# A change to a kernel

A Trainium2 kernel in Tile for eight cores. Each change is traced through the code before it is run; then its result is given, and at the end why.

## The inputs

From the reference program:

~~~python
kernel_name = 'mk_adj_resnorm_d2_adj_r2_282e44'
~~~

The reference program's inputs, by name, type and shape, before any split over the cores:

~~~text
x: bfloat16 [8, 1024, 128]
adj: bfloat16 [1024, 1024]
L0_gnn_W1: bfloat16 [128, 256]
L0_gnn_W2: bfloat16 [256, 512]
L0_gnn_W3: bfloat16 [512, 128]
L1_gnn_Wg0: bfloat16 [128, 128]
L1_gnn_bg0: bfloat16 [128]
L1_gnn_Wg1: bfloat16 [128, 128]
L1_gnn_bg1: bfloat16 [128]
L1_gnn_Wih: bfloat16 [4, 512, 128]
L1_gnn_Whh: bfloat16 [4, 512, 128]
L1_gnn_bih: bfloat16 [4, 512]
L1_gnn_bhh: bfloat16 [4, 512]
~~~

## The kernel

This version passes the check below.

~~~python
import concourse.bass as bass
import concourse.tile as tile
from concourse import mybir
from concourse.replica_groups import get_cc_xor_peer_info
BF = mybir.dt.bfloat16
F32 = mybir.dt.float32
ACT = mybir.ActivationFunctionType
ALU = mybir.AluOpType
P = 128
EPS = 1e-5
CHUNKS = ((0, 3), (384, 3), (768, 2))
GATES = (1, 0, 3, 2)
def input_shard_spec():
    return {"x": (("core_a", "core_b", "hbm"), None, None)}
def kernel(tc, ins, outs):
    nc = tc.nc
    out = outs[0]
    x, adj = ins["x"], ins["adj"]
    with (
        tc.tile_pool(name="const", bufs=1) as const,
        tc.tile_pool(name="work", bufs=2) as work,
        tc.tile_pool(name="cell", bufs=4) as cell,
        tc.tile_pool(name="psum", bufs=2, space=bass.MemoryType.PSUM) as psum,
    ):
        def mm():
            return psum.tile([P, 512], F32, tag="mm", name="mm", bufs=2)
        def big():
            return psum.tile([P, 4, 256], F32, tag="big", name="big", bufs=3)
        xs = const.tile([P, 8, P], BF, name="xs")
        for hf in range(2):
            nc.scalar.dma_start(
                out=xs[:, hf * 4:hf * 4 + 4, :], in_=x[0, hf * 512:hf * 512 + 512].rearrange("(t p) f -> p t f", p=P)
            )
        at = const.tile([P, 8, 1024], BF, name="at")
        wt = const.tile([P, 8, 1024], BF, name="wt")
        for nt in range(8):
            nc.sync.dma_start_transpose(
                out=at[:, :, nt * P:(nt + 1) * P], in_=adj[nt * P:(nt + 1) * P, :]
            )
        w1 = const.tile([P, 256], BF, name="w1")
        nc.scalar.dma_start(out=w1[:], in_=ins["L0_gnn_W1"][:, :])
        w2 = const.tile([P, 2, 512], BF, name="w2")
        nc.sync.dma_start(out=w2[:], in_=ins["L0_gnn_W2"].rearrange("(k p) h -> p k h", p=P))
        w3 = const.tile([P, 4, P], BF, name="w3")
        nc.sync.dma_start(out=w3[:], in_=ins["L0_gnn_W3"].rearrange("(k p) h -> p k h", p=P))
        xr = const.tile([P, 8, P], BF, name="xr")
        for lo, k in CHUNKS:
            nc.sync.dma_start(
                out=xr[:, lo // P:lo // P + k, :], in_=x[0, lo:lo + k * P].rearrange("(j q) f -> j q f", q=k)
            )
        wg = []
        bg = []
        for l in range(2):
            t = const.tile([P, P], BF, name=f"wg{l}")
            nc.sync.dma_start(out=t[:], in_=ins[f"L1_gnn_Wg{l}"][:, :])
            wg.append(t)
            t = const.tile([P, P], BF, name=f"bgt{l}")
            nc.sync.dma_start(
                out=t[:], in_=ins[f"L1_gnn_bg{l}"].rearrange("(o h) -> o h", o=1).to_broadcast([P, P])
            )
            bg.append(t)
        wihT = const.tile([P, 1, 2048], BF, name="wihT")
        whhT = const.tile([P, 1, 1536], BF, name="whhT")
        nc.sync.dma_start_transpose(out=wihT[:], in_=ins["L1_gnn_Wih"].rearrange("s g h -> (s g) h"))
        nc.sync.dma_start_transpose(out=whhT[:], in_=ins["L1_gnn_Whh"][1:4].rearrange("s g h -> (s g) h"))
        bias = const.tile([P, 2048], BF, name="bias")
        nc.gpsimd.memset(bias[:], 0.0)
        nc.sync.dma_start(out=bias[0:1, :], in_=ins["L1_gnn_bih"].rearrange("(o s) g -> o (s g)", o=1))
        nc.sync.dma_start(out=bias[1:2, :], in_=ins["L1_gnn_bhh"].rearrange("(o s) g -> o (s g)", o=1))
        ones = const.tile([P, 256], BF, name="ones")
        nc.vector.memset(ones[:], 1.0)
        epst = const.tile([P, 1], F32, name="epst")
        nc.vector.memset(epst[:], EPS)
        mhalf = const.tile([P, 4], F32, name="mhalf")
        nc.vector.memset(mhalf[:], -0.5)
        ident = const.tile([P, P], BF, name="ident")
        nc.gpsimd.memset(ident[:], 1.0)
        nc.gpsimd.affine_select(
            out=ident[:], in_=ident[:], pattern=[[-1, P]], base=0, channel_multiplier=1,
            compare_op=ALU.is_equal, fill=0.0,
        )
        h1 = const.tile([P, 8, 256], BF, name="h1")
        for nt in range(8):
            ns = slice(nt * P, (nt + 1) * P)
            nc.vector.tensor_tensor(out=wt[:, :, ns], in0=at[:, :, ns], in1=at[:, :, ns], op=ALU.mult)
            ps = mm()
            for mt in range(8):
                nc.tensor.matmul(ps[:, :P], lhsT=xs[:, mt, :], rhs=wt[:, mt, ns], start=mt == 0, stop=mt == 7)
            a1 = work.tile([P, P], BF, name="a1")
            nc.scalar.activation(a1[:], ps[:, :P], ACT.Copy)
            ps = mm()
            nc.tensor.matmul(ps[:, :256], lhsT=a1[:], rhs=w1[:], start=True, stop=True)
            nc.scalar.activation(h1[:, nt, :], ps[:, :256], ACT.Relu)
        s3 = const.tile([P, 8, P], BF, name="s3")
        for nh in range(2):
            ns = slice(nh * 512, nh * 512 + 512)
            a2 = work.tile([P, 2, 512], BF, name="a2")
            for c in range(2):
                pt = big()
                ps = pt.rearrange("p a b -> p (a b)")[:, :512]
                for mt in range(8):
                    nc.tensor.matmul(ps, lhsT=h1[:, mt, c * P:(c + 1) * P], rhs=wt[:, mt, ns], start=mt == 0, stop=mt == 7)
                nc.vector.tensor_copy(out=a2[:, c, :], in_=ps)
            h2 = work.tile([P, 4, 512], BF, name="h2")
            for hc in range(4):
                pt = big()
                ps = pt.rearrange("p a b -> p (a b)")[:, :512]
                for k in range(2):
                    nc.tensor.matmul(ps, lhsT=w2[:, k, hc * P:(hc + 1) * P], rhs=a2[:, k, :], start=k == 0, stop=k == 1)
                if hc % 2:
                    nc.vector.tensor_scalar_max(out=h2[:, hc, :], in0=ps, scalar1=0.0)
                else:
                    nc.scalar.activation(h2[:, hc, :], ps, ACT.Relu)
            ps = mm()
            for q in range(4):
                for k in range(4):
                    nc.tensor.matmul(
                        ps[:, q * P:(q + 1) * P], lhsT=h2[:, k, q * P:(q + 1) * P], rhs=w3[:, k, :],
                        start=k == 0, stop=k == 3,
                    )
            nc.scalar.activation(
                s3[:, nh * 4:nh * 4 + 4, :], ps[:].rearrange("p (a b) -> p a b", a=4), ACT.Copy
            )
        x1 = const.tile([P, 8, P], BF, name="x1")
        x1T = const.tile([P, 1024], BF, name="x1T")
        u0 = const.tile([P, 8, P], BF, name="u0")
        for lo, k in CHUNKS:
            t0 = lo // P
            hi = lo + k * P
            pt = big()
            mv = work.tile([P, 3, 2], F32, name="mv")
            rstd = work.tile([P, 3], F32, name="rstd")
            st = work.tile([P, 3, 6], F32, name="st")
            for q in range(k):
                ps = pt[:, q, :P]
                nc.tensor.matmul(ps, lhsT=ident[:], rhs=xr[:, t0 + q, :], start=True, stop=False)
                for mt in range(8):
                    nc.tensor.matmul(ps, lhsT=wt[:, mt, lo + q:hi:k], rhs=s3[:, mt, :], start=False, stop=mt == 7)
                nc.vector.bn_stats(out=st[:, q, :], in_=ps)
                nc.vector.bn_aggr(out=mv[:, q, :], in_=st[:, q, :])
            nc.scalar.activation(rstd[:, :k], mv[:, :k, 1], ACT.Sqrt, bias=epst[:])
            nc.vector.reciprocal(out=rstd[:, :k], in_=rstd[:, :k])
            tp = psum.tile([P, 3, P], BF, tag="mm", name="tp", bufs=2)
            for q in range(k):
                nc.vector.tensor_scalar(
                    out=x1[:, t0 + q, :], in0=pt[:, q, :P], scalar1=mv[:, q, 0:1], scalar2=rstd[:, q:q + 1],
                    op0=ALU.subtract, op1=ALU.mult,
                )
                nc.tensor.transpose(tp[:, q, :], x1[:, t0 + q, :], ident[:])
            nc.scalar.activation(x1T[:, lo:hi].rearrange("f (j q) -> f q j", q=k), tp[:, :k, :], ACT.Copy)
            ps = mm()
            for q in range(k):
                nt = t0 + q
                nc.tensor.matmul(ps[:, q * P:(q + 1) * P], lhsT=x1T[:, nt * P:(nt + 1) * P], rhs=wg[0][:], start=True, stop=True)
                nc.vector.tensor_tensor(out=u0[:, nt, :], in0=ps[:, q * P:(q + 1) * P], in1=bg[0][:], op=ALU.add)
        h0T = const.tile([P, 1024], BF, name="h0T")
        u1 = const.tile([P, 8, P], BF, name="u1")
        H = const.tile([P, 1024], BF, name="H")
        for nh in range(2):
            ns = slice(nh * 512, nh * 512 + 512)
            pt = big()
            ps = pt.rearrange("p a b -> p (a b)")[:, :512]
            for mt in range(8):
                nc.tensor.matmul(ps, lhsT=u0[:, mt, :], rhs=at[:, mt, ns], start=mt == 0, stop=mt == 7)
            nc.scalar.activation(h0T[:, ns], ps, ACT.Relu)
            ps = mm()
            for q in range(4):
                nt = nh * 4 + q
                nc.tensor.matmul(ps[:, q * P:(q + 1) * P], lhsT=h0T[:, nt * P:(nt + 1) * P], rhs=wg[1][:], start=True, stop=True)
                nc.vector.tensor_tensor(out=u1[:, nt, :], in0=ps[:, q * P:(q + 1) * P], in1=bg[1][:], op=ALU.add)
        for lo, k in CHUNKS:
            n = k * P
            pt = big()
            ps = pt.rearrange("p a b -> p (a b)")[:, :n]
            for mt in range(8):
                nc.tensor.matmul(ps, lhsT=u1[:, mt, :], rhs=at[:, mt, lo:lo + n], start=mt == 0, stop=mt == 7)
            nc.vector.tensor_scalar_max(out=H[:, lo:lo + n], in0=ps, scalar1=0.0)
        def step(p, t, w0, nw, state):
            pt = big()
            slots = (1, 2, 3) if t == 0 else (0, 1, 2, 3)
            first = p * w0 + t
            xin = H[:, first:first + p * (nw - 1) + 1:p]
            for s in slots:
                gi = GATES[s]
                col = (p - 1) * 512 + gi * P
                start = s % 2 == 0 or s == slots[0]
                nc.tensor.matmul(pt[:, s, :nw], lhsT=bias[:, col:col + P], rhs=ones[:, :nw], start=start, stop=False, skip_group_check=True)
                nc.tensor.matmul(pt[:, s, :nw], lhsT=wihT[:, 0, col:col + P], rhs=xin, start=False, stop=t == 0, skip_group_check=True)
            if t:
                for s in slots:
                    col = (p - 2) * 512 + GATES[s] * P
                    nc.tensor.matmul(pt[:, s, :nw], lhsT=whhT[:, 0, col:col + P], rhs=state["h"], start=False, stop=True, skip_group_check=True)
            sg = cell.tile([P, 3, 256], BF, name="sg")
            gg = cell.tile([P, 256], BF, name="gg")
            lo = slots[0]
            nc.scalar.activation(sg[:, lo:3, :nw], pt[:, lo:3, :nw], ACT.Sigmoid)
            nc.scalar.activation(gg[:, :nw], pt[:, 3, :nw], ACT.Tanh)
            c = cell.tile([P, 256], BF, name="c")
            if t == 0:
                nc.vector.tensor_tensor(out=c[:, :nw], in0=sg[:, 1, :nw], in1=gg[:, :nw], op=ALU.mult)
            else:
                fc = cell.tile([P, 256], BF, name="fc")
                nc.vector.tensor_tensor(out=fc[:, :nw], in0=sg[:, 0, :nw], in1=state["c"], op=ALU.mult)
                ig = cell.tile([P, 256], BF, name="ig")
                nc.vector.tensor_tensor(out=ig[:, :nw], in0=sg[:, 1, :nw], in1=gg[:, :nw], op=ALU.mult)
                nc.vector.tensor_tensor(out=c[:, :nw], in0=fc[:, :nw], in1=ig[:, :nw], op=ALU.add)
            tc_ = cell.tile([P, 256], BF, name="tc_")
            nc.scalar.activation(tc_[:, :nw], c[:, :nw], ACT.Tanh)
            if t == p - 1:
                nc.vector.tensor_tensor(out=xin, in0=sg[:, 2, :nw], in1=tc_[:, :nw], op=ALU.mult)
            else:
                h = cell.tile([P, 256], BF, name="h")
                nc.vector.tensor_tensor(out=h[:, :nw], in0=sg[:, 2, :nw], in1=tc_[:, :nw], op=ALU.mult)
                state["h"] = h[:, :nw]
                state["c"] = c[:, :nw]
        for q in range(4):
            step(1, 0, q * 256, 256, {})
        for p in (2, 3, 4):
            states = [{} for _ in CHUNKS]
            for t in range(p):
                for (lo, k), state in zip(CHUNKS, states):
                    step(p, t, lo // p, k * P // p, state)
        mine = const.tile([P, 8, P], BF, name="mine")
        every = const.tile([P, 8, 8, P], BF, name="every")
        with tc.collective(replica_groups=[list(range(8))], shared_outs=[every[:]], sems=3) as cc:
            for ci, (lo, k) in enumerate(CHUNKS):
                t0 = lo // P
                hi = lo + k * P
                tp = psum.tile([P, 3, P], BF, tag="mm", name="tp", bufs=2)
                for q in range(k):
                    nc.tensor.transpose(tp[:, q, :], H[:, lo + q:hi:k], ident[:])
                y = work.tile([P, 3, P], F32, name="y")
                nc.vector.tensor_tensor(out=y[:, :k, :], in0=tp[:, :k, :], in1=x1[:, t0:t0 + k, :], op=ALU.add)
                mv = work.tile([P, 3, 2], F32, name="mv2")
                st = work.tile([P, 3, 6], F32, name="st2")
                rstd = work.tile([P, 3], F32, name="rstd2")
                for q in range(k):
                    nc.vector.bn_stats(out=st[:, q, :], in_=y[:, q, :])
                    nc.vector.bn_aggr(out=mv[:, q, :], in_=st[:, q, :])
                nc.vector.tensor_scalar_add(out=rstd[:, :k], in0=mv[:, :k, 1], scalar1=EPS)
                nc.gpsimd.tensor_tensor(out=rstd[:, :k], in0=rstd[:, :k], in1=mhalf[:, :k], op=ALU.pow)
                for q in range(k):
                    nc.vector.tensor_scalar(
                        out=mine[:, t0 + q, :], in0=y[:, q, :], scalar1=mv[:, q, 0:1], scalar2=rstd[:, q:q + 1],
                        op0=ALU.subtract, op1=ALU.mult,
                    )
                sl = slice(t0, t0 + k)
                for arm in tc.SwitchCoreId([mybir.EngineType.Pool, mybir.EngineType.SP]):
                    r = arm.logical % 8
                    if r == 0:
                        nc.sync.dma_start(
                            out=out[0, lo:hi].rearrange("(j q) f -> j q f", q=k), in_=mine[:, sl, :]
                        )
                        if ci == 0:
                            cc.wait_entry_barrier(synchronizes=[every[:]])
                        cc.wait_inc(cc.sems[ci], 80, acquire=[every[:]])
                        nc.sync.dma_start(
                            out=out[1:8, lo:hi].rearrange("r (j q) f -> j r q f", q=k), in_=every[:, 1:8, sl, :]
                        )
                    else:
                        peer = get_cc_xor_peer_info(arm.logical, r, node_id_4=arm.node_id_4)
                        cc.remote_dma(
                            every[:, r, sl, :], mine[:, sl, :], remote_sem=cc.sems[ci], pid=peer.peer_pid,
                            routing_id=peer.peer_routing_id, dma_engine_mask=peer.peer_dma_mask,
                        )
~~~

## The check

Each version is built for the chip and then run in the instruction-level simulator with its race detector on. The run must end, and the outputs must be finite and agree with the reference within bounds. A version can fail by a data race, a semaphore race, a deadlock, NaN or inf, wrong values, a read of memory that it has not written, or a refusal by the build. The simulator fills memory that was never written with NaN and refuses most reads of bytes that still belong to an earlier tile. Tile gives a tile its slot at its first write; tiles of one tag take their slots in the order in which the code first writes them, while other ready work may be reordered; a deadlock over slots is found when the kernel is built.

## Change 1, to the kernel above

~~~diff
--- before.py
+++ after.py
@@ -6,9 +6,10 @@
 F32 = mybir.dt.float32
 ACT = mybir.ActivationFunctionType
 ALU = mybir.AluOpType
+PSUM = bass.MemoryType.PSUM
 P = 128
 EPS = 1e-5
-CHUNKS = ((0, 3), (384, 3), (768, 2))
+STREAMS = ((0, 384), (384, 768), (768, 1024))
 GATES = (1, 0, 3, 2)
 def input_shard_spec():
     return {"x": (("core_a", "core_b", "hbm"), None, None)}
@@ -20,12 +21,9 @@
         tc.tile_pool(name="const", bufs=1) as const,
         tc.tile_pool(name="work", bufs=2) as work,
         tc.tile_pool(name="cell", bufs=4) as cell,
-        tc.tile_pool(name="psum", bufs=2, space=bass.MemoryType.PSUM) as psum,
     ):
-        def mm():
-            return psum.tile([P, 512], F32, tag="mm", name="mm", bufs=2)
-        def big():
-            return psum.tile([P, 4, 256], F32, tag="big", name="big", bufs=3)
+        ones = const.tile([P, 512], BF, name="ones")
+        nc.vector.memset(ones[:], 1.0)
         xs = const.tile([P, 8, P], BF, name="xs")
         for hf in range(2):
             nc.scalar.dma_start(
@@ -43,20 +41,15 @@
         nc.sync.dma_start(out=w2[:], in_=ins["L0_gnn_W2"].rearrange("(k p) h -> p k h", p=P))
         w3 = const.tile([P, 4, P], BF, name="w3")
         nc.sync.dma_start(out=w3[:], in_=ins["L0_gnn_W3"].rearrange("(k p) h -> p k h", p=P))
-        xr = const.tile([P, 8, P], BF, name="xr")
-        for lo, k in CHUNKS:
-            nc.sync.dma_start(
-                out=xr[:, lo // P:lo // P + k, :], in_=x[0, lo:lo + k * P].rearrange("(j q) f -> j q f", q=k)
-            )
         wg = []
         bg = []
         for l in range(2):
             t = const.tile([P, P], BF, name=f"wg{l}")
             nc.sync.dma_start(out=t[:], in_=ins[f"L1_gnn_Wg{l}"][:, :])
             wg.append(t)
-            t = const.tile([P, P], BF, name=f"bgt{l}")
+            t = const.tile([P, 1, P], BF, name=f"bgt{l}")
             nc.sync.dma_start(
-                out=t[:], in_=ins[f"L1_gnn_bg{l}"].rearrange("(o h) -> o h", o=1).to_broadcast([P, P])
+                out=t[:, 0, :], in_=ins[f"L1_gnn_bg{l}"].rearrange("(o h) -> o h", o=1).to_broadcast([P, P])
             )
             bg.append(t)
         wihT = const.tile([P, 1, 2048], BF, name="wihT")
@@ -67,124 +60,224 @@
         nc.gpsimd.memset(bias[:], 0.0)
         nc.sync.dma_start(out=bias[0:1, :], in_=ins["L1_gnn_bih"].rearrange("(o s) g -> o (s g)", o=1))
         nc.sync.dma_start(out=bias[1:2, :], in_=ins["L1_gnn_bhh"].rearrange("(o s) g -> o (s g)", o=1))
-        ones = const.tile([P, 256], BF, name="ones")
-        nc.vector.memset(ones[:], 1.0)
-        epst = const.tile([P, 1], F32, name="epst")
-        nc.vector.memset(epst[:], EPS)
-        mhalf = const.tile([P, 4], F32, name="mhalf")
+        mhalf = const.tile([P, 8], F32, name="mhalf")
         nc.vector.memset(mhalf[:], -0.5)
+        frac = const.tile([P, 1], BF, name="frac")
+        nc.vector.memset(frac[:], 1.0 / P)
         ident = const.tile([P, P], BF, name="ident")
         nc.gpsimd.memset(ident[:], 1.0)
         nc.gpsimd.affine_select(
             out=ident[:], in_=ident[:], pattern=[[-1, P]], base=0, channel_multiplier=1,
             compare_op=ALU.is_equal, fill=0.0,
         )
-        h1 = const.tile([P, 8, 256], BF, name="h1")
-        for nt in range(8):
-            ns = slice(nt * P, (nt + 1) * P)
-            nc.vector.tensor_tensor(out=wt[:, :, ns], in0=at[:, :, ns], in1=at[:, :, ns], op=ALU.mult)
+        warm = work.tile([P, 1], BF, name="warm")
+        nc.scalar.activation(warm[:], ones[:, 0:1], ACT.Sigmoid)
+        every = const.tile([P, 8, 3, 4, P], BF, name="every")
+        nc.gpsimd.memset(every[:].rearrange("p a b c d -> p (a b c d)"), 0.0)
+        def centered(t, k, name):
+            s = work.tile([P, k], F32, name="s" + name)
+            nc.vector.tensor_reduce(out=s[:], in_=t[:], axis=mybir.AxisListType.X, op=ALU.add, negate=True)
+            nc.vector.tensor_scalar_mul(out=s[:], in0=s[:], scalar1=1.0 / P)
+            c = const.tile([P, k, P], BF, name="c" + name)
+            nc.gpsimd.tensor_tensor(
+                out=c[:], in0=t[:], in1=s[:].rearrange("p (k o) -> p k o", o=1).to_broadcast([P, k, P]), op=ALU.add
+            )
+            return c
+        def rsqrt(var_ps, k, name):
+            r = const.tile([P, k], F32, name=name)
+            nc.vector.tensor_scalar_add(out=r[:], in0=var_ps, scalar1=EPS)
+            nc.gpsimd.tensor_tensor(out=r[:], in0=r[:], in1=mhalf[:, :k], op=ALU.pow)
+            return r
+        x1 = const.tile([P, 9, P], BF, name="x1")
+        H = const.tile([P, 1024], BF, name="H")
+        with tc.tile_pool(name="psg", bufs=4, space=PSUM) as psg:
+            def acc():
+                return psg.tile([P, 512], F32, tag="acc", name="acc")
+            def mm(dt=F32):
+                return psg.tile([P, 512], dt, tag="mm", name="mm")
             ps = mm()
-            for mt in range(8):
-                nc.tensor.matmul(ps[:, :P], lhsT=xs[:, mt, :], rhs=wt[:, mt, ns], start=mt == 0, stop=mt == 7)
-            a1 = work.tile([P, P], BF, name="a1")
-            nc.scalar.activation(a1[:], ps[:, :P], ACT.Copy)
-            ps = mm()
-            nc.tensor.matmul(ps[:, :256], lhsT=a1[:], rhs=w1[:], start=True, stop=True)
-            nc.scalar.activation(h1[:, nt, :], ps[:, :256], ACT.Relu)
-        s3 = const.tile([P, 8, P], BF, name="s3")
-        for nh in range(2):
-            ns = slice(nh * 512, nh * 512 + 512)
-            a2 = work.tile([P, 2, 512], BF, name="a2")
-            for c in range(2):
-                pt = big()
-                ps = pt.rearrange("p a b -> p (a b)")[:, :512]
+            for i in range(10):
+                nc.tensor.matmul(ps[:], lhsT=ones[:, :P], rhs=ones[:], start=True, stop=True)
+            h1 = const.tile([P, 8, 256], BF, name="h1")
+            a2p = [[acc() for nh in range(2)] for c in range(2)]
+            def layer2(i):
+                for nh in range(i // 4 + 1):
+                    hi = min(i + 1, nh * 4 + 4)
+                    for c in range(2):
+                        nc.tensor.matmul(
+                            a2p[c][nh][:, :hi * P - nh * 512], lhsT=h1[:, i, c * P:(c + 1) * P],
+                            rhs=wt[:, i, nh * 512:hi * P], start=i == nh * 4, stop=i == 7, skip_group_check=True,
+                        )
+                    if nh == i // 4:
+                        for mt in range(i):
+                            for c in range(2):
+                                nc.tensor.matmul(
+                                    a2p[c][nh][:, i * P - nh * 512:(i + 1) * P - nh * 512],
+                                    lhsT=h1[:, mt, c * P:(c + 1) * P], rhs=wt[:, mt, i * P:(i + 1) * P],
+                                    start=False, stop=False, skip_group_check=True,
+                                )
+            for nt in range(8):
+                ns = slice(nt * P, (nt + 1) * P)
+                nc.vector.tensor_tensor(out=wt[:, :, ns], in0=at[:, :, ns], in1=at[:, :, ns], op=ALU.mult)
+                ps = mm()
                 for mt in range(8):
-                    nc.tensor.matmul(ps, lhsT=h1[:, mt, c * P:(c + 1) * P], rhs=wt[:, mt, ns], start=mt == 0, stop=mt == 7)
-                nc.vector.tensor_copy(out=a2[:, c, :], in_=ps)
-            h2 = work.tile([P, 4, 512], BF, name="h2")
-            for hc in range(4):
-                pt = big()
-                ps = pt.rearrange("p a b -> p (a b)")[:, :512]
-                for k in range(2):
-                    nc.tensor.matmul(ps, lhsT=w2[:, k, hc * P:(hc + 1) * P], rhs=a2[:, k, :], start=k == 0, stop=k == 1)
-                if hc % 2:
-                    nc.vector.tensor_scalar_max(out=h2[:, hc, :], in0=ps, scalar1=0.0)
+                    nc.tensor.matmul(ps[:, :P], lhsT=xs[:, mt, :], rhs=wt[:, mt, ns], start=mt == 0, stop=mt == 7)
+                a1 = work.tile([P, P], BF, name="a1")
+                nc.scalar.activation(a1[:], ps[:, :P], ACT.Copy)
+                ps = mm()
+                nc.tensor.matmul(ps[:, :256], lhsT=a1[:], rhs=w1[:], start=True, stop=True)
+                nc.scalar.activation(h1[:, nt, :], ps[:, :256], ACT.Relu)
+                layer2(nt)
+            xc = centered(xs, 8, "x")
+            w3c = centered(w3, 4, "w")
+            s3 = const.tile([P, 8, P], BF, name="s3")
+            a2 = const.tile([P, 2, 1024], BF, name="a2")
+            h2 = const.tile([P, 4, 1024], BF, name="h2")
+            yp = [None, None]
+            def evac_relu(eng, out, ps):
+                if eng:
+                    nc.vector.tensor_scalar_max(out=out, in0=ps, scalar1=0.0)
                 else:
-                    nc.scalar.activation(h2[:, hc, :], ps, ACT.Relu)
-            ps = mm()
-            for q in range(4):
-                for k in range(4):
+                    nc.scalar.activation(out, ps, ACT.Relu)
+            def evac(eng, out, ps):
+                if eng:
+                    nc.vector.tensor_copy(out=out, in_=ps)
+                else:
+                    nc.scalar.activation(out, ps, ACT.Copy)
+            def hidden(nh, hcs):
+                ns = slice(nh * 512, nh * 512 + 512)
+                for hc in hcs:
+                    ps = mm()
+                    for k in range(2):
+                        nc.tensor.matmul(ps[:], lhsT=w2[:, k, hc * P:(hc + 1) * P], rhs=a2[:, k, ns], start=k == 0, stop=k == 1)
+                    evac_relu(hc % 2, h2[:, hc, ns], ps[:])
+            def support(nh):
+                ps = mm()
+                for q in range(4):
+                    nt = nh * 4 + q
+                    for k in range(4):
+                        nc.tensor.matmul(
+                            ps[:, q * P:(q + 1) * P], lhsT=h2[:, k, nt * P:(nt + 1) * P], rhs=w3c[:, k, :],
+                            start=k == 0, stop=k == 3,
+                        )
+                for g in range(2):
+                    nt = nh * 4 + g * 2
+                    evac(g, s3[:, nt:nt + 2, :], ps[:, g * 256:g * 256 + 256].rearrange("p (a b) -> p a b", a=2))
+            def aggregate(pt, lhs, w, lo, hi, mts, start=False):
+                for mt in mts:
                     nc.tensor.matmul(
-                        ps[:, q * P:(q + 1) * P], lhsT=h2[:, k, q * P:(q + 1) * P], rhs=w3[:, k, :],
-                        start=k == 0, stop=k == 3,
-                    )
-            nc.scalar.activation(
-                s3[:, nh * 4:nh * 4 + 4, :], ps[:].rearrange("p (a b) -> p a b", a=4), ACT.Copy
-            )
-        x1 = const.tile([P, 8, P], BF, name="x1")
-        x1T = const.tile([P, 1024], BF, name="x1T")
-        u0 = const.tile([P, 8, P], BF, name="u0")
-        for lo, k in CHUNKS:
-            t0 = lo // P
-            hi = lo + k * P
-            pt = big()
-            mv = work.tile([P, 3, 2], F32, name="mv")
-            rstd = work.tile([P, 3], F32, name="rstd")
-            st = work.tile([P, 3, 6], F32, name="st")
-            for q in range(k):
-                ps = pt[:, q, :P]
-                nc.tensor.matmul(ps, lhsT=ident[:], rhs=xr[:, t0 + q, :], start=True, stop=False)
-                for mt in range(8):
-                    nc.tensor.matmul(ps, lhsT=wt[:, mt, lo + q:hi:k], rhs=s3[:, mt, :], start=False, stop=mt == 7)
-                nc.vector.bn_stats(out=st[:, q, :], in_=ps)
-                nc.vector.bn_aggr(out=mv[:, q, :], in_=st[:, q, :])
-            nc.scalar.activation(rstd[:, :k], mv[:, :k, 1], ACT.Sqrt, bias=epst[:])
-            nc.vector.reciprocal(out=rstd[:, :k], in_=rstd[:, :k])
-            tp = psum.tile([P, 3, P], BF, tag="mm", name="tp", bufs=2)
-            for q in range(k):
-                nc.vector.tensor_scalar(
-                    out=x1[:, t0 + q, :], in0=pt[:, q, :P], scalar1=mv[:, q, 0:1], scalar2=rstd[:, q:q + 1],
-                    op0=ALU.subtract, op1=ALU.mult,
+                        pt, lhsT=lhs[:, mt, :], rhs=w[:, mt, lo:hi], start=start and mt == 0, stop=mt == 7,
+                        skip_group_check=True,
+                    )
+            for nh in range(2):
+                for c in range(2):
+                    evac(c, a2[:, c, nh * 512:nh * 512 + 512], a2p[c][nh][:])
+            hidden(0, range(4))
+            hidden(1, range(2))
+            support(0)
+            hidden(1, range(2, 4))
+            for nh in range(2):
+                yp[nh] = acc()
+                for q in range(4):
+                    nc.tensor.matmul(
+                        yp[nh][:, q * P:(q + 1) * P], lhsT=xc[:, nh * 4 + q, :], rhs=ident[:], start=q == 0, stop=False,
+                        skip_group_check=True,
+                    )
+            aggregate(yp[0][:], s3, wt, 0, 512, range(4))
+            support(1)
+            aggregate(yp[1][:], s3, wt, 512, 1024, range(4))
+            yb = const.tile([P, 1024], BF, name="yb")
+            sq = const.tile([P, 1024], BF, name="sq")
+            u0 = const.tile([P, 8, P], BF, name="u0")
+            for lo, hi in ((0, 512), (512, 768), (768, 1024)):
+                pt = yp[lo // 512][:, lo % 512:lo % 512 + hi - lo]
+                aggregate(pt, s3, wt, lo, hi, range(4, 8))
+                nc.scalar.activation(sq[:, lo:hi], pt, ACT.Square)
+                nc.vector.tensor_copy(out=yb[:, lo:hi], in_=pt)
+                k = (hi - lo) // P
+                t0 = lo // P
+                vp = mm()
+                for q in range(k):
+                    nc.tensor.matmul(vp[:, q:q + 1], lhsT=sq[:, lo + q * P:lo + (q + 1) * P], rhs=frac[:], start=True, stop=True)
+                r = rsqrt(vp[:, :k], k, f"r{lo}")
+                ps = mm()
+                for q in range(k):
+                    nc.tensor.matmul(ps[:, q * P:(q + 1) * P], lhsT=yb[:, lo + q * P:lo + (q + 1) * P], rhs=wg[0][:], start=True, stop=True)
+                for q in range(k):
+                    nc.vector.scalar_tensor_tensor(
+                        out=u0[:, t0 + q, :], in0=ps[:, q * P:(q + 1) * P], scalar=r[:, q:q + 1], in1=bg[0][:, 0, :],
+                        op0=ALU.mult, op1=ALU.add,
+                    )
+            h0T = const.tile([P, 1024], BF, name="h0T")
+            u1 = const.tile([P, 8, P], BF, name="u1")
+            hp = [acc(), acc()]
+            for m0, m1 in ((0, 4), (4, 6)):
+                for nh in range(2):
+                    aggregate(hp[nh][:], u0, at, nh * 512, nh * 512 + 512, range(m0, m1), start=m0 == 0)
+            for nh in range(2):
+                ns = slice(nh * 512, nh * 512 + 512)
+                aggregate(hp[nh][:], u0, at, nh * 512, nh * 512 + 512, range(6, 8))
+                for g in range(2):
+                    evac_relu(g, h0T[:, nh * 512 + g * 256:nh * 512 + g * 256 + 256], hp[nh][:, g * 256:g * 256 + 256])
+                ps = mm()
+                for q in range(4):
+                    nt = nh * 4 + q
+                    nc.tensor.matmul(ps[:, q * P:(q + 1) * P], lhsT=h0T[:, nt * P:(nt + 1) * P], rhs=wg[1][:], start=True, stop=True)
+                nc.vector.tensor_tensor(
+                    out=u1[:, nh * 4:nh * 4 + 4, :], in0=ps[:].rearrange("p (a b) -> p a b", a=4),
+                    in1=bg[1][:].to_broadcast([P, 4, P]), op=ALU.add,
                 )
-                nc.tensor.transpose(tp[:, q, :], x1[:, t0 + q, :], ident[:])
-            nc.scalar.activation(x1T[:, lo:hi].rearrange("f (j q) -> f q j", q=k), tp[:, :k, :], ACT.Copy)
-            ps = mm()
-            for q in range(k):
-                nt = t0 + q
-                nc.tensor.matmul(ps[:, q * P:(q + 1) * P], lhsT=x1T[:, nt * P:(nt + 1) * P], rhs=wg[0][:], start=True, stop=True)
-                nc.vector.tensor_tensor(out=u0[:, nt, :], in0=ps[:, q * P:(q + 1) * P], in1=bg[0][:], op=ALU.add)
-        h0T = const.tile([P, 1024], BF, name="h0T")
-        u1 = const.tile([P, 8, P], BF, name="u1")
-        H = const.tile([P, 1024], BF, name="H")
-        for nh in range(2):
-            ns = slice(nh * 512, nh * 512 + 512)
-            pt = big()
-            ps = pt.rearrange("p a b -> p (a b)")[:, :512]
-            for mt in range(8):
-                nc.tensor.matmul(ps, lhsT=u0[:, mt, :], rhs=at[:, mt, ns], start=mt == 0, stop=mt == 7)
-            nc.scalar.activation(h0T[:, ns], ps, ACT.Relu)
-            ps = mm()
-            for q in range(4):
-                nt = nh * 4 + q
-                nc.tensor.matmul(ps[:, q * P:(q + 1) * P], lhsT=h0T[:, nt * P:(nt + 1) * P], rhs=wg[1][:], start=True, stop=True)
-                nc.vector.tensor_tensor(out=u1[:, nt, :], in0=ps[:, q * P:(q + 1) * P], in1=bg[1][:], op=ALU.add)
-        for lo, k in CHUNKS:
-            n = k * P
-            pt = big()
-            ps = pt.rearrange("p a b -> p (a b)")[:, :n]
-            for mt in range(8):
-                nc.tensor.matmul(ps, lhsT=u1[:, mt, :], rhs=at[:, mt, lo:lo + n], start=mt == 0, stop=mt == 7)
-            nc.vector.tensor_scalar_max(out=H[:, lo:lo + n], in0=ps, scalar1=0.0)
-        def step(p, t, w0, nw, state):
-            pt = big()
+            hs = []
+            for lo, hi in STREAMS:
+                pt = acc()
+                hs.append(pt)
+                aggregate(pt[:, :hi - lo], u1, at, lo, hi, range(4), start=True)
+            for pt, (lo, hi) in zip(hs, STREAMS):
+                aggregate(pt[:, :hi - lo], u1, at, lo, hi, range(4, 8))
+                evac_relu(1, H[:, lo:hi], pt[:, :hi - lo])
+            rows = [(slice(half * 512 + r, half * 512 + 512, 4), P) for half in range(2) for r in range(3)]
+            rows += [(slice(lo + 3, hi, 4), (hi - lo) // 4) for lo, hi in STREAMS]
+            vp = mm()
+            for i, (cols, n) in enumerate(rows):
+                nc.tensor.matmul(vp[:n, i:i + 1], lhsT=sq[:, cols], rhs=frac[:], start=True, stop=True)
+            var = const.tile([P, 9], F32, name="var")
+            nc.vector.memset(var[:], 1.0)
+            nc.vector.tensor_scalar_add(out=var[:, :6], in0=vp[:, :6], scalar1=EPS)
+            for i in range(6, 9):
+                n = rows[i][1]
+                nc.vector.tensor_scalar_add(out=var[:n, i:i + 1], in0=vp[:n, i:i + 1], scalar1=EPS)
+            rr = const.tile([P, 9], F32, name="rr")
+            nc.gpsimd.tensor_tensor(out=rr[:], in0=var[:], in1=mhalf[:, 0:1].to_broadcast([P, 9]), op=ALU.pow)
+            for g in range(3):
+                ps = mm()
+                for q in range(3):
+                    cols, n = rows[g * 3 + q]
+                    nc.tensor.matmul(ps[:n, q * P:(q + 1) * P], lhsT=yb[:, cols], rhs=ident[:], start=True, stop=True)
+                if g < 2:
+                    nc.vector.tensor_tensor(
+                        out=x1[:, g * 3:g * 3 + 3, :], in0=ps[:, :384].rearrange("p (a b) -> p a b", a=3),
+                        in1=rr[:, g * 3:g * 3 + 3].rearrange("p (a o) -> p a o", o=1).to_broadcast([P, 3, P]), op=ALU.mult,
+                    )
+                else:
+                    for q in range(3):
+                        n = rows[6 + q][1]
+                        nc.vector.tensor_scalar_mul(
+                            out=x1[:n, 6 + q, :], in0=ps[:n, q * P:(q + 1) * P], scalar1=rr[:n, 6 + q:7 + q]
+                        )
+        def step(pt, p, t, w0, nw, state):
             slots = (1, 2, 3) if t == 0 else (0, 1, 2, 3)
             first = p * w0 + t
             xin = H[:, first:first + p * (nw - 1) + 1:p]
+            lo = slots[0]
+            banks = set()
             for s in slots:
-                gi = GATES[s]
-                col = (p - 1) * 512 + gi * P
-                start = s % 2 == 0 or s == slots[0]
-                nc.tensor.matmul(pt[:, s, :nw], lhsT=bias[:, col:col + P], rhs=ones[:, :nw], start=start, stop=False, skip_group_check=True)
+                col = (p - 1) * 512 + GATES[s] * P
+                bank = s // 2 if p < 3 else 0
+                nc.tensor.matmul(
+                    pt[:, s, :nw], lhsT=bias[:, col:col + P], rhs=ones[:, :nw], start=bank not in banks, stop=False,
+                    skip_group_check=True,
+                )
+                banks.add(bank)
                 nc.tensor.matmul(pt[:, s, :nw], lhsT=wihT[:, 0, col:col + P], rhs=xin, start=False, stop=t == 0, skip_group_check=True)
             if t:
                 for s in slots:
@@ -192,7 +285,6 @@
                     nc.tensor.matmul(pt[:, s, :nw], lhsT=whhT[:, 0, col:col + P], rhs=state["h"], start=False, stop=True, skip_group_check=True)
             sg = cell.tile([P, 3, 256], BF, name="sg")
             gg = cell.tile([P, 256], BF, name="gg")
-            lo = slots[0]
             nc.scalar.activation(sg[:, lo:3, :nw], pt[:, lo:3, :nw], ACT.Sigmoid)
             nc.scalar.activation(gg[:, :nw], pt[:, 3, :nw], ACT.Tanh)
             c = cell.tile([P, 256], BF, name="c")
@@ -213,53 +305,75 @@
                 nc.vector.tensor_tensor(out=h[:, :nw], in0=sg[:, 2, :nw], in1=tc_[:, :nw], op=ALU.mult)
                 state["h"] = h[:, :nw]
                 state["c"] = c[:, :nw]
-        for q in range(4):
-            step(1, 0, q * 256, 256, {})
-        for p in (2, 3, 4):
-            states = [{} for _ in CHUNKS]
-            for t in range(p):
-                for (lo, k), state in zip(CHUNKS, states):
-                    step(p, t, lo // p, k * P // p, state)
-        mine = const.tile([P, 8, P], BF, name="mine")
-        every = const.tile([P, 8, 8, P], BF, name="every")
-        with tc.collective(replica_groups=[list(range(8))], shared_outs=[every[:]], sems=3) as cc:
-            for ci, (lo, k) in enumerate(CHUNKS):
-                t0 = lo // P
-                hi = lo + k * P
-                tp = psum.tile([P, 3, P], BF, tag="mm", name="tp", bufs=2)
-                for q in range(k):
-                    nc.tensor.transpose(tp[:, q, :], H[:, lo + q:hi:k], ident[:])
-                y = work.tile([P, 3, P], F32, name="y")
-                nc.vector.tensor_tensor(out=y[:, :k, :], in0=tp[:, :k, :], in1=x1[:, t0:t0 + k, :], op=ALU.add)
-                mv = work.tile([P, 3, 2], F32, name="mv2")
-                st = work.tile([P, 3, 6], F32, name="st2")
-                rstd = work.tile([P, 3], F32, name="rstd2")
-                for q in range(k):
-                    nc.vector.bn_stats(out=st[:, q, :], in_=y[:, q, :])
-                    nc.vector.bn_aggr(out=mv[:, q, :], in_=st[:, q, :])
-                nc.vector.tensor_scalar_add(out=rstd[:, :k], in0=mv[:, :k, 1], scalar1=EPS)
-                nc.gpsimd.tensor_tensor(out=rstd[:, :k], in0=rstd[:, :k], in1=mhalf[:, :k], op=ALU.pow)
+        def windows(p, lo, hi):
+            return lo // p, hi // p - lo // p
+        with tc.tile_pool(name="psa", bufs=4, space=PSUM, reuse_waits="tile") as psa:
+            for q in range(4):
+                step(psa.tile([P, 4, 256], F32, name="wide"), 1, 0, q * 256, 256, {})
+            states = [{} for _ in STREAMS]
+            for t in range(2):
+                for s, state in zip(STREAMS, states):
+                    step(psa.tile([P, 4, 256], F32, name="wide"), 2, t, *windows(2, *s), state)
+        mine = const.tile([P, 3, 4, P], BF, name="mine")
+        with (
+            tc.tile_pool(name="psb", bufs=6, space=PSUM, reuse_waits="tile") as psb,
+            tc.tile_pool(name="psf", bufs=2, space=PSUM, reuse_waits="tile") as psf,
+            tc.collective(replica_groups=[list(range(8))], shared_outs=[every[:]], sems=5) as cc,
+        ):
+            state = {"first": True}
+            def finish(i, slots, n, cols, dst, rank_dst, store):
+                k = len(slots)
+                ps = psf.tile([P, 3, P], F32, name="fin")
+                st = cell.tile([P, 3, 6], F32, name="st")
+                mv = cell.tile([P, 3, 2], F32, name="mv")
+                r = cell.tile([P, 3], F32, name="rf")
+                for q in range(k):
+                    nc.tensor.matmul(ps[:n, q, :], lhsT=ident[:, :n], rhs=x1[:, slots[q], :], start=True, stop=False)
+                    nc.tensor.matmul(ps[:n, q, :], lhsT=H[:, cols[q]], rhs=ident[:], start=False, stop=True)
+                    nc.vector.bn_stats(out=st[:n, q, :], in_=ps[:n, q, :])
+                    nc.vector.bn_aggr(out=mv[:n, q, :], in_=st[:n, q, :])
+                nc.vector.tensor_scalar_add(out=r[:n, :k], in0=mv[:n, :k, 1], scalar1=EPS)
+                nc.gpsimd.tensor_tensor(out=r[:n, :k], in0=r[:n, :k], in1=mhalf[:n, :k], op=ALU.pow)
                 for q in range(k):
                     nc.vector.tensor_scalar(
-                        out=mine[:, t0 + q, :], in0=y[:, q, :], scalar1=mv[:, q, 0:1], scalar2=rstd[:, q:q + 1],
+                        out=dst[:, q, :], in0=ps[:n, q, :], scalar1=mv[:n, q, 0:1], scalar2=r[:n, q:q + 1],
                         op0=ALU.subtract, op1=ALU.mult,
                     )
-                sl = slice(t0, t0 + k)
-                for arm in tc.SwitchCoreId([mybir.EngineType.Pool, mybir.EngineType.SP]):
-                    r = arm.logical % 8
-                    if r == 0:
-                        nc.sync.dma_start(
-                            out=out[0, lo:hi].rearrange("(j q) f -> j q f", q=k), in_=mine[:, sl, :]
-                        )
-                        if ci == 0:
+                nc.sync.dma_start(out=store(slice(0, 1))[:, 0], in_=dst)
+                for arm in tc.SwitchCoreId([mybir.EngineType.Pool]):
+                    rk = arm.logical % 8
+                    if rk == 0:
+                        if state["first"]:
                             cc.wait_entry_barrier(synchronizes=[every[:]])
-                        cc.wait_inc(cc.sems[ci], 80, acquire=[every[:]])
-                        nc.sync.dma_start(
-                            out=out[1:8, lo:hi].rearrange("r (j q) f -> j r q f", q=k), in_=every[:, 1:8, sl, :]
-                        )
+                        cc.wait_inc(cc.sems[i], 80, acquire=[rank_dst(slice(1, 8))])
                     else:
-                        peer = get_cc_xor_peer_info(arm.logical, r, node_id_4=arm.node_id_4)
+                        peer = get_cc_xor_peer_info(arm.logical, rk, node_id_4=arm.node_id_4)
                         cc.remote_dma(
-                            every[:, r, sl, :], mine[:, sl, :], remote_sem=cc.sems[ci], pid=peer.peer_pid,
+                            rank_dst(rk), dst, remote_sem=cc.sems[i], pid=peer.peer_pid,
                             routing_id=peer.peer_routing_id, dma_engine_mask=peer.peer_dma_mask,
                         )
+                state["first"] = False
+                nc.sync.dma_start(out=store(slice(1, 8)), in_=rank_dst(slice(1, 8)))
+            def finish_half(half):
+                finish(
+                    half, [half * 3 + r for r in range(3)], P,
+                    [slice(half * 512 + r, half * 512 + 512, 4) for r in range(3)],
+                    mine[:, half, 0:3, :], lambda rk: every[:, rk, half, 0:3, :],
+                    lambda rk: out[rk, half * 512:half * 512 + 512].rearrange("r (j q) f -> j r q f", q=4)[:, :, 0:3, :],
+                )
+            def finish_stream(s):
+                lo, hi = STREAMS[s]
+                n = (hi - lo) // 4
+                finish(
+                    2 + s, [6 + s], n, [slice(lo + 3, hi, 4)], mine[:n, s, 3:4, :], lambda rk: every[:n, rk, s, 3:4, :],
+                    lambda rk: out[rk, lo:hi].rearrange("r (j q) f -> j r q f", q=4)[:, :, 3:4, :],
+                )
+            for p in (3, 4):
+                states = [{} for _ in STREAMS]
+                for t in range(p):
+                    for s, st in zip(STREAMS, states):
+                        step(psb.tile([P, 4, P], F32, name="narrow"), p, t, *windows(p, *s), st)
+            for half in range(2):
+                finish_half(half)
+            for s in range(3):
+                finish_stream(s)
~~~

### Trace

1. Hunks in order.
   - Constants: `CHUNKS` becomes `STREAMS` (0–384, 384–768, 768–1024). The single PSUM pool goes, and `ones` moves to the front at 512 wide.
   - Loads: `xr` is dropped, and `bgt` tiles become [P,1,P].
   - Helpers: `mhalf` grows to 8 columns, `frac` is new, and `every` becomes [P,8,3,4,P] with a memset. `centered` and `rsqrt` are new. `x1` becomes [P,9,P].
   - Dense part: pool `psg` has tags `acc` and `mm`, 4 slots each. Layer 2 accumulates incrementally into `a2p`, and the normalisation works on transposed `yp`.
   - Rows: `rows`, `vp`, `var` and `rr` refill `x1` per residue mod 4.
   - Cells: `step` takes `pt` from pools `psa`, then `psb`.
   - Tail: `finish` uses `psf`, five semaphores, and stores outside the switch arms.

2. PSUM space. Each `psg` tile is 512 fp32, one 2 KiB bank, so 4 + 4 = 8 banks. `psa` has 4 tiles of 4 KiB, 8 banks. `psb` has 6 tiles of 2 KiB and `psf` has 2 tiles of 1.5 KiB padded to a bank, again 8. Each set fits exactly.

3. Slots of `acc`. The four `a2p` tiles fill the ring, and their last reads are the `evac` calls, written before `yp[nh] = acc()`. `hp` takes the other two. `hs` needs three: two come from `yp`, last read by the Square and the `yb` copy, and one from `hp`, last read by `evac_relu`. All those readers precede the new writers in the dataflow, so no cycle forms.

4. Does `layer2` lose partial sums through `start`? At i=0, columns 0:128 start and clear the bank's bits. At i=1 the write covers 0:256: 0:128 adds, while 128:256 finds clear bits and overwrites. Then mt=0 adds into 128:256. At i=4, nh=0 adds over 512 columns; nh=1 starts on 0:128, then mt 0..3 add there. At i=7, nh=1 covers 0:512, and mt 0..6 add into 384:512. Each pair (mt, column block) occurs once. The Trainium skill's PSUM page states that matmuls without `first_mm` add or overwrite according to the bit, which gives this result. Each `wt` block is written before its use, since trip nt writes all mt for `ns`.

5. Mean removal. `xc` subtracts the row mean of `xs`; `w3c` subtracts each row's mean over output features, so `s3` and `yp` have nearly zero mean per node. `yp[nh]` starts once at q=0, the other q blocks overwrite on clear bits, and `aggregate` adds mt 0–3 and then 4–7. `vp` gets mean squares through `frac` = 1/128. The result (yb·wg0)·r + bg0 equals the old normalise-then-multiply form up to rounding. `u0` stays in natural node order.

6. Same-bank accesses in the 512–768 and 768–1024 trips: PE writes columns 256:512 of `yp[1]` while ACT and DVE may read 0:256. The framework orders two engines on one bank of a tensor. This closes.

7. `rows`. Six entries are `half*512+r` step 4, 128 columns each. The last three are `lo+3:hi:4`, with n = 96, 96, 64. `vp[:n, i:i+1]` is written for exactly those partitions, and `var` reads only `[:n]` for i in 6..8. `rr` reads all of `var`: are partitions 96–127 of columns 6–8 defined there? `nc.vector.memset(var[:], 1.0)` fills them first.

8. Who writes `x1`? For g=0 and g=1, `x1[:, g*3:g*3+3, :]` covers all 128 partitions of slots 0–5. For g=2 the line is `out=x1[:n, 6 + q, :]`: slot 6 gets partitions 0–95, slot 7 0–95, slot 8 0–63. The declaration `x1 = const.tile([P, 9, P], BF, name="x1")` has no memset after it. The memsets in the code cover `ones`, `bias`, `mhalf`, `frac`, `ident`, `every` and `var` only.

9. `step`. For p=1 and 2, `bank = s // 2` matches two 256-wide slots per bank, and the first matmul per bank starts. For p≥3, four 128-wide slots share one bank, and one start suffices. Windows for p=3 are 128, 128 and 341−256=85; for p=4 they are 96, 96, 64. All fit 128 columns, and the last p=3 index is 1022, inside H.

10. `finish` for halves: n=128, `ident[:, :128]`, slots 0–5, all defined. For streams, `finish_stream(0)` passes slots [6], n=96. The matmul is `lhsT=ident[:, :n], rhs=x1[:, slots[q], :]`. Does the narrowing to n limit the rows read? It narrows only the columns of `ident`, that is, the output partitions. The contraction still runs over 128 partitions, so rows 96–127 of `x1[:, 6, :]` are read, and step 8 shows that nothing wrote them. Stream 1 repeats this in slot 7, and stream 2 reads rows 64–127 of slot 8.

11. Would the zeros of `ident` hide it? Rows 96–127 of `ident[:, :96]` are zero, but the fill is NaN and 0·NaN is NaN, so each output element of `ps[:96, 0, :]` would be NaN. It would pass `bn_stats` into `mine` and `out`. No schedule avoids this, as no writer exists.

12. Remaining places. Semaphores 0–4 are one per `finish` call; 80 is the unchanged threshold, and the builder's split of increments is not printed. Stores now run outside the arms, so other ranks read `every`, which the new memset fills. `mine[:n, s, 3:4, :]` and `every[:n, …]` are read only in `[:n]`. Whether `out` is private to a core is not shown.

13. Weighing. The dense algebra, the bank sharing and the slots hold. The certain fault is the read of partitions n..127 of `x1` slots 6–8 by the identity matmul in `finish_stream`, on every core and schedule. The read of unwritten memory is the origin, and NaN in the output is its consequence. The forecast is a failure by the unwritten read, with NaN as the alternative face of the same fault.

Verdict before the run: it reads memory that it has not written, or goes out of bounds (chance of passing: 4 in 100).

### Result

The version read memory that it had not written, or went out of bounds.

~~~text
concourse.bass_interp.WorkerFailure: Worker process crashed during simulation: 1 (exit code 1), 2 (exit code 1), 3 (exit code 1), 4 (exit code 1), 5 (exit code 1), 6 (exit code 1), 7 (exit code 1), 8 (exit code 1)
Worker 1 raised RuntimeError: Attempt to read data for sbuf tensor x1_151 (id: 25) accessed memory that's partially uninitialized
(The other workers' errors are in this exception's `raised`, and on stderr.)
~~~

## Trying a fix

Steps 8 and 10 found it: the message's `x1_151` is `x1`, partially uninitialized in slots 6–8. A repair can define rows n..127 there. Zeroing them before the `x1[:n, 6 + q, :]` writes serves all three streams and leaves every matmul's 128-row contraction as it is.

~~~diff
--- before.py
+++ after.py
@@ -90,4 +90,5 @@
             return r
         x1 = const.tile([P, 9, P], BF, name="x1")
+        nc.gpsimd.memset(x1[:, 6:9, :], 0.0)
         H = const.tile([P, 1024], BF, name="H")
         with tc.tile_pool(name="psg", bufs=4, space=PSUM) as psg:
~~~

The memset covers every partition of slots 6–8, and the later writes of `x1[:n, ...]` overlap it, so they are ordered after it. Rows n..127 then contribute zero times zero. No tile, slot or semaphore is added. What could still fail is hidden behind the first fault: the stores outside the arms on all cores, and the unchanged count of 80 for sends of 96 and 64 partitions. Both look likely to hold. Chance of passing: 80 in 100.

The patched version passed the check.

The run confirms that the zero fill removes the refused read and that the check passes; the patched version was not run on a chip. The patch cures the fault and keeps the whole change, at the price of one more Pool instruction. The read in `finish` is another place to mend, with `ident[:n, :n]` against `x1[:n, slots[q], :]`, which no run tested. The pass does not show how the 80 is made up.

## Why change 1 failed

The deciding rule, that bytes must be written before they are read, comes from the stated check. A column slice of `ident` limits the output partitions and leaves the contraction rows alone.

Before the change the reads of `x1` were protected because `x1` had full-partition writes for all eight tiles.

On a chip (not run), the zero entries of `ident` cancel finite leftovers, but a leftover NaN or infinity would give NaN in the sums, so the harm depends on leftovers.

The trace in hindsight. The forecast was right. Steps 8 and 10 decided it, and both hold. Recounted and holding as well: 8 banks in each pool set, the `layer2` column ranges, the windows 128, 128, 85 and the last index 1022. The words "in the dataflow" in step 3 do not fit `yp`: its first matmuls read only `xc` and `ident`, so there the `evac` readers come first only in the order of the code.

Step 11's spread of NaN was never reached, since the read itself was refused. Step 12 left open the split behind 80 and whether `out` is private. The patched version passes with those lines unchanged, so neither makes a fault in the simulator; the run does not show the split itself or whether `out` is private.

To carry over. When a change writes only the first n partitions of a tile, check each matmul that takes it as an operand: slicing the columns of the other operand narrows the output, and the contraction still reads every partition of the unsliced one.
